# A change to a kernel

A Trainium2 kernel in Tile for eight cores. Each change is traced through the code before it is run; then its result is given, and at the end why.

## The inputs

From the reference program:

~~~python
kernel_name = 'mk_conv_seq_d1_conv_nhwc768_1cf10e'
_drawn_inputs = setup_float32
def setup_float32(seed: int = 0):
    np.random.seed(seed)
    _w = jnp.asarray
    def _rec_inputs():
        import jax
        import jax.numpy as jnp
        _gk = jax.random.key(0)
        x = -4.65e-05 + 0.9999 * jax.random.normal(jax.random.fold_in(_gk, 1), (1, 256, 256, 768), jnp.float32)
        return x
    x = _rec_inputs()
    def _L0_conv_setup():
        import jax, jax.numpy as jnp
        import numpy as np
        SPARSITY_THRESHOLD = 0.01
        HARD_THRESH_FRAC = 1.0
        def softshrink(x, lam):
            return jnp.where(x > lam, x - lam, jnp.where(x < -lam, x + lam, jnp.zeros_like(x)))
        def compl_mul_add_act(a, b, c):
            tmp = jnp.einsum('bxykis,kiot->stbxyko', a, b)
            real = tmp[0, 0] - tmp[1, 1]
            imag = tmp[1, 0] + tmp[0, 1]
            return jnp.stack([real, imag], axis=-1) + c
        key = jax.random.key(0)
        k = jax.random.split(key, 5)
        B, H, W, C = (1, 256, 256, 768)
        nb, bs, factor = (8, 96, 1)
        scale = 0.02
        return {'x': jax.random.normal(k[0], (B, H, W, C), dtype=jnp.float32), 'w1': scale * jax.random.normal(k[1], (nb, bs, bs * factor, 2), dtype=jnp.float32), 'b1': scale * jax.random.normal(k[2], (nb, bs * factor, 2), dtype=jnp.float32), 'w2': scale * jax.random.normal(k[3], (nb, bs * factor, bs, 2), dtype=jnp.float32), 'b2': scale * jax.random.normal(k[4], (nb, bs, 2), dtype=jnp.float32)}
    _L0_conv_all = _L0_conv_setup()
    _L0_conv_in = {k: v for k, v in _L0_conv_all.items() if k in ('w1', 'b1', 'w2', 'b2', )}
    del _L0_conv_all
    return {
        "x": x,
        "L0_conv_w1": _L0_conv_in["w1"],
        "L0_conv_b1": _L0_conv_in["b1"],
        "L0_conv_w2": _L0_conv_in["w2"],
        "L0_conv_b2": _L0_conv_in["b2"],
    }
def setup_float32(seed=0):
    import zlib
    import numpy as np
    out = dict(_drawn_inputs(seed))
    spreads = {}
    factors = {'L0_conv_b1': 8.0}
    for name, (base, spread) in spreads.items():
        noise = np.random.default_rng([zlib.crc32(name.encode()), seed]).standard_normal(out[name].shape)
        drawn = base * np.exp(spread * noise) if base else spread * noise
        out[name] = jnp.asarray(drawn.astype(out[name].dtype))
    for name, factor in factors.items():
        out[name] = (out[name] * factor).astype(out[name].dtype)
    return out
def setup_inputs():
    return {k: jnp.asarray(v).astype(jnp.bfloat16) for k, v in setup_float32(0).items()}
~~~

## The kernel

This version passes the check below.

~~~python
import numpy as np
from concourse import mybir, bass
from concourse.libnrt import PhysicalAddress, logical_to_physical_core_id, get_dma_mask_from_physical
BF = mybir.dt.bfloat16
F32 = mybir.dt.float32
ALU = mybir.AluOpType
ACT = mybir.ActivationFunctionType
LAM = 0.01
def input_shard_spec():
    return {}
def build_tables(p):
    h = np.arange(256)
    w = np.arange(128)
    m = np.arange(128)
    kh = np.arange(128) + 1
    th = 2 * np.pi / 256
    i16 = 1 / 16.0
    FH = np.zeros((256, 2, 128))
    FH[:, 0, :] = np.cos(th * np.outer(h, kh))
    FH[:, 1, :] = -np.sin(th * np.outer(h, kh))
    FH[:, 0, 127] = 1.0
    FH[:, 1, 127] = (-1.0) ** h
    FH *= i16
    kw = 2 * m + p
    C = np.cos(th * np.outer(w, kw))
    S = np.sin(th * np.outer(w, kw))
    sg = np.where(kw > 128, -1.0, 1.0)
    FW = np.zeros((2, 128, 2, 128))
    FW[0, :, 0] = C
    FW[0, :, 1] = -S * sg
    FW[1, :, 0] = S
    FW[1, :, 1] = C * sg
    FW *= i16
    kq = 2 * np.arange(64) + p
    Cq = np.cos(th * np.outer(w, kq))
    Sq = np.sin(th * np.outer(w, kq))
    FS = np.zeros((2, 128, 258))
    for r in range(2):
        FS[r, :, 64 * r:64 * r + 64] = Cq
        FS[r, :, 128 + 64 * r:128 + 64 * r + 64] = -Sq
        if p == 0:
            FS[r, :, 256 + r] = (-1.0) ** w
    FS *= i16
    wt = np.where((kw == 0) | (kw == 128), 1.0, 2.0)[:, None]
    Cm = C.T * wt
    Sm = S.T * wt
    IW = np.zeros((2, 128, 2, 128))
    IW[0, :, 0] = Cm
    IW[0, :, 1] = Sm
    IW[1, :, 0] = -Sm * sg[:, None]
    IW[1, :, 1] = Cm * sg[:, None]
    IW *= i16
    PM = np.zeros((2, 2, 128, 128))
    for mm in range(128):
        k = 2 * mm + p
        if k == 0:
            PM[0, 0, 0, mm] = 1.0
            PM[0, 1, 64, mm] = 1.0
        elif k < 128:
            PM[0, 0, mm, mm] = 0.5
            PM[1, 0, 64 + mm, mm] = -0.5
            PM[1, 1, mm, mm] = 0.5
            PM[0, 1, 64 + mm, mm] = 0.5
        elif k > 128:
            q = 128 - mm - p
            PM[0, 0, q, mm] = 0.5
            PM[1, 0, 64 + q, mm] = 0.5
            PM[1, 1, q, mm] = 0.5
            PM[0, 1, 64 + q, mm] = -0.5
    IH = np.zeros((2, 128, 256))
    IH[0] = np.cos(th * np.outer(kh, h))
    IH[1] = -np.sin(th * np.outer(kh, h))
    IH[0, 127] = 1.0
    IH[1, 127] = (-1.0) ** h
    IH *= i16
    SC = np.zeros((128, 10))
    if p == 0:
        lo = (np.arange(128) < 127) / 8.0
        hi = (np.arange(128) == 127) / 8.0
        for v in range(2):
            sv = 1.0 - 2.0 * v
            SC[:, v] = lo + sv * hi
            SC[:, 2 + v] = sv * lo
            SC[:, 4 + v] = -sv * lo
            SC[:, 6 + v] = sv * hi
        SC[:, 8] = -lo
    ID = 0.5 * np.eye(128)
    parts = dict(
        FH=np.concatenate([FH[:128].reshape(128, -1), FH[128:].reshape(128, -1)], 1),
        FW=np.concatenate([FW[0].reshape(128, -1), FW[1].reshape(128, -1)], 1),
        FS=np.concatenate([FS[0], FS[1]], 1),
        IW=np.concatenate([IW[0].reshape(128, -1), IW[1].reshape(128, -1)], 1),
        PM=PM.transpose(2, 0, 1, 3).reshape(128, -1),
        IH=np.concatenate([IH[0], IH[1]], 1),
        ID=ID,
        IQ=0.5 * ID,
        IN=-0.5 * ID,
        SC=SC,
    )
    offs, o = {}, 0
    for k, v in parts.items():
        offs[k] = (o, v.shape[1])
        o += v.shape[1]
    return np.concatenate(list(parts.values()), 1).astype(np.float32), offs
def phys_rank(arm, q):
    return logical_to_physical_core_id(arm.logical - arm.logical % 8 + q, arm.node_id_4, trn_type="TRN2")
def kernel(tc, ins, outs):
    nc = tc.nc
    out = outs[0]
    x = ins["x"]
    pid = nc.partition_id()
    par = pid // 4
    blk0 = pid % 4
    ET = mybir.EngineType
    GRP = [list(range(8))]
    WC = 8
    NCH = 128 // WC
    t0, offs = build_tables(0)
    t1, _ = build_tables(1)
    tab_d = nc.inline_tensor(np.stack([t0, t1]).astype(mybir.dt.np(BF)), name="dfttab")
    from contextlib import ExitStack
    with ExitStack() as es:
        def pool(name, bufs, stack=es, **kw):
            return stack.enter_context(tc.tile_pool(name=name, bufs=bufs, **kw))
        cst = pool("cst", 1)
        wrk = pool("wrk", 2)
        wk1 = pool("wk1", 1)
        ps = pool("ps", 4, space=bass.MemoryType.PSUM)
        bigA = pool("bigA", 1)
        es.enter_context(tc.manual_schedule(engines={ET.PE, ET.Activation, ET.DVE, ET.Pool, ET.SP}))
        U = [bigA.tile([128, 2, 128, 96], BF, name="U0"), None]
        def x_load(g, ht, w0, n, ld, eng):
            hs = slice(ht * 128, ht * 128 + 128)
            cs = slice(g * 384, g * 384 + 384)
            for wh in range(2):
                eng[wh].dma_start(out=ld[:, wh, :, :], in_=x[0, hs, bass.ds(pid * 16 + (wh * 128 + w0), n), cs])
        def x_fold(ld, F, n, ps_=(0, 1)):
            for p in ps_:
                nc.vector.tensor_tensor(F[:, 4 * p:4 * p + 4, :, :],
                                        ld[:, 0, :, :].rearrange("p w (b c) -> p b w c", b=4),
                                        ld[:, 1, :, :].rearrange("p w (b c) -> p b w c", b=4),
                                        ALU.add if p == 0 else ALU.subtract)
        with ExitStack() as early:
            eld = pool("eld", 4, early)
            efo = pool("efo", 2, early)
            lds = []
            for ht in range(2):
                for u in range(2):
                    ld = eld.tile([128, 2, 8, 384], BF, name="ld")
                    x_load(0, ht, 8 * u, 8, ld, (nc.sync, nc.scalar))
                    lds.append(ld)
            tab = cst.tile([128, t0.shape[1]], BF, name="tab")
            FO = offs["FW"][0]
            nc.sync.dma_start(out=tab[:, 0:FO], in_=tab_d[bass.ds(par, 1), :, 0:FO].rearrange("a p f -> (a p) f"))
            def T(name):
                o, n = offs[name]
                return tab[:, o:o + n]
            FH = T("FH").rearrange("p (t q) -> p t q", t=2)
            FW = T("FW").rearrange("p (r q) -> p r q", r=2)
            FS = T("FS").rearrange("p (r q) -> p r q", r=2)
            IW = T("IW").rearrange("p (r q) -> p r q", r=2)
            PM = T("PM").rearrange("p (a r w) -> p a r w", a=2, r=2)
            IH = T("IH").rearrange("p (r h) -> p r h", r=2)
            ID, IQ, IN = T("ID"), T("IQ"), T("IN")
            scal = cst.tile([128, 10], F32, name="scal")
            neglam = cst.tile([128, 1], F32, name="neglam")
            nc.vector.memset(neglam[:], -LAM)
            Xt = [cst.tile([97, 4, 2, 128], BF, name=f"X{i}") for i in range(3)]
            OA = [cst.tile([128, 2, 512], BF, name=f"OA{i}") for i in range(2)]
            OB = [cst.tile([65, 2, 512], BF, name=f"OB{i}") for i in range(2)]
            Et = cst.tile([97, 2, 2, 128], BF, name="Et")
            for t in Xt:
                nc.gpsimd.memset(t[96:97, :, 0, :], 1.0)
            for t in OB:
                nc.gpsimd.memset(t[64:65, :, :], 1.0)
            nc.gpsimd.memset(Et[96:97, 0, :, :], 1.0)
            with tc.collective(replica_groups=GRP, shared_outs=[U[0][:]], sems=2, alternate_barrier_sems=True) as cc:
                incs = []
                for ht in range(2):
                    F = efo.tile([128, 8, 16, 96], BF, name="F")
                    for u in range(2):
                        x_fold(lds[2 * ht + u], F[:, :, 8 * u:8 * u + 8, :], 8)
                    incs.append(cc.remote_dma_broadcast_einops(
                        U[0][:, ht].rearrange("p (r w) c -> p r (w c)", r=8), F[:].rearrange("p s w c -> p s (w c)"),
                        remote_sem=cc.sems[ht], rearrange="R P S F -> S P R F"))
                for ht in range(2):
                    cc.wait_inc(cc.sems[ht], incs[ht], acquire=[U[0][:, ht]])
            Wt = []
            for g in range(2):
                W = []
                W += [cst.tile([97, 2, 96], BF, name=f"wa_{g}"), cst.tile([96, 2, 96], BF, name=f"wb_{g}")]
                W += [cst.tile([128, 2, 96], BF, name=f"wA_{g}"), cst.tile([65, 2, 96], BF, name=f"wB_{g}")]
                W.append(cst.tile([96, 2, 96], BF, name=f"wn_{g}"))
                Wt.append(W)
        raws = []
        def const_load(rp):
            nc.scalar.dma_start(out=tab[:, FO:], in_=tab_d[bass.ds(par, 1), :, FO:].rearrange("a p f -> (a p) f"))
            for g in range(2):
                blk = blk0 + 4 * g
                raw1 = rp.tile([96, 192], BF, name=f"raw1{g}")
                raw2 = rp.tile([96, 192], BF, name=f"raw2{g}")
                rb = rp.tile([97, 192], BF, name=f"rb{g}")
                nc.scalar.dma_start(out=raw1[:], in_=ins["L0_conv_w1"][bass.ds(blk, 1)].rearrange("a i o t -> (a i) (o t)"))
                nc.scalar.dma_start(out=raw2[:], in_=ins["L0_conv_w2"][bass.ds(blk, 1)].rearrange("a i o t -> (a i) (o t)"))
                nc.scalar.dma_start(out=rb[96:97, :], in_=ins["L0_conv_b1"][bass.ds(blk, 1)].rearrange("a o t -> a (o t)"))
                nc.scalar.dma_start(out=rb[64:65, :], in_=ins["L0_conv_b2"][bass.ds(blk, 1)].rearrange("a o t -> a (o t)"))
                raws.append((raw1, raw2, rb))
        def const_prep():
            nc.vector.tensor_copy(scal[:], T("SC"))
            for g in range(2):
                raw1, raw2, rb = raws[g]
                wa, wb, wA, wB, wn = Wt[g]
                rv = raw1[:].rearrange("p (o t) -> p t o", t=2)
                nc.vector.tensor_copy(wa[0:96, :, :], rv)
                nc.vector.tensor_copy(wa[96:97, :, :], rb[96:97, :].rearrange("p (o t) -> p t o", t=2))
                nc.vector.tensor_scalar_mul(wb[:, 0, :], rv[:, 1, :], -1.0)
                nc.vector.tensor_copy(wb[:, 1, :], rv[:, 0, :])
                rv = raw2[:].rearrange("p (o t) -> p t o", t=2)
                nc.vector.tensor_copy(wA[0:96, :, :], rv)
                for src, dst in ((0, wA[96:128]), (32, wB[0:32]), (64, wB[32:64])):
                    nc.vector.tensor_scalar_mul(dst[:, 0, :], rv[src:src + 32, 1, :], -1.0)
                    nc.vector.tensor_copy(dst[:, 1, :], rv[src:src + 32, 0, :])
                nc.vector.tensor_copy(wB[64:65, :, :], rb[64:65, :].rearrange("p (o t) -> p t o", t=2))
                nc.vector.tensor_scalar_mul(wn[:], wb[:], -1.0)
        bigB = pool("bigB", 1)
        U[1] = bigB.tile([128, 2, 128, 96], BF, name="U1")
        buf = bigB.tile([128, 128, 2, 96], BF, name="buf")
        def evac(eng, dst, src):
            if eng == "A":
                nc.scalar.copy(dst, src)
            else:
                nc.vector.tensor_copy(dst, src)
        def compute_steps(g):
            u_ = U[g]
            w1a, w1b, w2A, w2B, w1n = (t[:].rearrange("p t o -> p (t o)") for t in Wt[g])
            steps = []
            def stepA(i):
                c0 = 4 * i
                P = ps.tile([128, 1024], F32, name="P")
                for c in range(4):
                    for ht in range(2):
                        po = P[:, c * 256:(c + 1) * 256]
                        if g == 0:
                            nc.tensor.matmul(po, u_[:, ht, :, c0 + c], FH[:, ht, :], start=(ht == 0), stop=(ht == 1))
                        else:
                            nc.tensor.matmul(po.rearrange("p (q v) -> p v q", v=2)[:, 1 - ht], u_[:, ht, :, c0 + c],
                                             FH[:, 0, :].rearrange("p (q v) -> p v q", v=2)[:, 1 - ht], start=True, stop=True)
                evac("A" if (i % 4 if g else i % 2 == 0) else "V", buf[:, :, :, c0:c0 + 4], P[:].rearrange("p (c r s) -> p s r c", c=4, r=2))
            for i in range(24):
                steps.append((1.05 if g == 0 else 0.75, lambda i=i: stepA(i)))
            order = [31] + list(range(31))
            def stB(k):
                grp = order[k]
                X = Xt[k % 3]
                P = ps.tile([128, 1024], F32, name="P")
                for j in range(4):
                    s = grp * 4 + j
                    rh = FS if s == 127 else FW
                    for r in range(2):
                        nc.tensor.matmul(P[0:96, j * 256:(j + 1) * 256], buf[:, s, r, :], rh[:, r, 0:256], start=(r == 0), stop=(r == 1))
                nc.scalar.copy(X[0:96].rearrange("p j r m -> p (j r m)"), P[0:96, :])
                n = 3 if grp == 31 else 4
                (nc.gpsimd if g == 0 else nc.vector).tensor_copy(Et[0:96, :, :, grp * 4:grp * 4 + n],
                               X[0:96].rearrange("p j r (a m) -> p r a j m", a=2)[:, :, :, 0:n, 0])
                if grp == 31:
                    PX = ps.tile([128, 1024], F32, name="P")
                    for r in range(2):
                        nc.tensor.matmul(PX[0:96, 0:2], buf[:, 127, r, :], FS[:, r, 256:258], start=(r == 0), stop=(r == 1))
                    nc.scalar.copy(Et[0:96, 0, :, 127], PX[0:96, 0:2])
                    nc.vector.memset(Et[0:96, 1, :, 127], 0.0)
            def stC1A(q):
                PA = ps.tile([128, 2, 512], F32, name="P")
                for h in range(2):
                    nc.tensor.matmul(PA[:, h, :], w1a[:, 0:128], Xt[(2 * q + h) % 3][0:97, :, 0, :], start=True, stop=False)
                    nc.tensor.matmul(PA[:, h, :], w1b[:, 0:128], Xt[(2 * q + h) % 3][0:96, :, 1, :], start=False, stop=True)
                nc.scalar.activation(OA[q % 2][:], PA[:], ACT.Relu)
            def stC1B(q):
                PB = ps.tile([128, 1024], F32, name="P")
                for r, w in enumerate((w1a, w1b)):
                    for h in range(2):
                        nc.tensor.matmul(PB[64 * h:64 * h + 64, 0:512], w[:, 128:192], Xt[(2 * q + h) % 3][0:97 - r, :, r, :],
                                         start=(r == 0), stop=(r == 1), tile_position=(0, 64 * h))
                nc.scalar.activation(OB[q % 2][0:64, 0, :], PB[0:64, 0:512], ACT.Relu)
                if g == 0 or q % 2:
                    nc.vector.tensor_scalar_max(OB[q % 2][0:64, 1, :], PB[64:128, 0:512], 0.0)
                else:
                    nc.scalar.activation(OB[q % 2][0:64, 1, :], PB[64:128, 0:512], ACT.Relu)
            def c2_shrink(oa, ob, slots, dst):
                P2 = ps.tile([128, 2, 512], F32, name="P")
                n = len(slots)
                for j, sl in enumerate(slots):
                    po = P2[:, j // 2, (j % 2) * 192:(j % 2) * 192 + 192]
                    nc.tensor.matmul(po, oa[:, sl], w2A, start=True, stop=False)
                    nc.tensor.matmul(po, ob[:, sl], w2B, start=False, stop=True)
                nb = (n + 1) // 2
                src = P2[:, 0:nb, 0:384]
                tt = wrk.tile([128, 2, 384], BF, name="tt")
                nc.scalar.activation(tt[:, 0:nb, :], src, ACT.Relu, bias=neglam[:, 0:1])
                nc.vector.scalar_tensor_tensor(dst, src, LAM, tt[:, 0:nb, :], ALU.add, ALU.min)
            def stC2(k):
                grp = order[k]
                c2_shrink(OA[k // 2 % 2][:, k % 2, :], OB[k // 2 % 2][:, k % 2, :], [slice(j * 128, j * 128 + 128) for j in range(4)],
                          buf[:, grp * 4:grp * 4 + 4, :, :].rearrange("p (b j) r c -> p b (j r c)", b=2))
            def perm():
                P = ps.tile([128, 1024], F32, name="P")
                for ro in range(2):
                    for r in range(2):
                        nc.tensor.matmul(P[:, ro * 96:ro * 96 + 96], PM[:, r, ro, :], buf[:, 127, r, :], start=(r == 0), stop=(r == 1))
                nc.scalar.copy(buf[:, 127, :, :].rearrange("p r c -> p (r c)"), P[:, 0:192])
            def stepBC(q, h):
                if q + 1 < 16:
                    stB(2 * q + 2 + h)
                if h == 0 and 0 <= q < 16:
                    stC1A(q)
                    stC1B(q)
                if q >= 1:
                    stC2(2 * q - 2 + h)
                if q == 2 and h == 1:
                    perm()
                if q == 16 and h == 1:
                    stX1()
                    stX2()
            for q in range(-1, 17):
                for h in range(2):
                    t = (1.6 if h == 0 and 0 <= q < 16 else 0) + (1.05 if q < 15 else 0) + (0.8 if q >= 1 else 0)
                    steps.append((t, lambda q=q, h=h: stepBC(q, h)))
            eb = wk1.tile([128, 2, 192], BF, name="eb")
            S = wk1.tile([128, 2, 2, 96], BF, name="S")
            st = wk1.tile([128, 96], BF, name="st")
            def stX1():
                PC = ps.tile([128, 2, 512], F32, name="P")
                for t, cs in enumerate((slice(0, 128), slice(128, 192))):
                    po = PC[0:cs.stop - cs.start, t, 0:256]
                    nc.tensor.matmul(po, w1a[:, cs], Et[0:97, 0].rearrange("p a s -> p (a s)"), start=True, stop=False)
                    nc.tensor.matmul(po, w1n[:, cs], Et[0:96, 1].rearrange("p a s -> p (a s)"), start=False, stop=True)
                nc.scalar.activation(OA[0][:, 0, 0:256], PC[:, 0, 0:256], ACT.Relu)
                nc.scalar.activation(OB[0][0:64, 0, 0:256], PC[0:64, 1, 0:256], ACT.Relu)
            def stX2():
                ext = wrk.tile([128, 2, 384], BF, name="tt")[:, 0:1, :]
                c2_shrink(OA[0][:, 0, :], OB[0][:, 0, :], [slice(0, 128), slice(128, 256)], ext)
                ev = ext[:, 0, :].rearrange("p (a r c) -> p a r c", a=2, r=2)
                for v in range(2):
                    sc = lambda i: scal[:, i:i + 1]
                    nc.vector.tensor_scalar_mul(st[:], ev[:, 1, 0, :], sc(2 + v))
                    nc.vector.scalar_tensor_tensor(S[:, 0, v, :], ev[:, 0, 0, :], sc(v), st[:], ALU.mult, ALU.add)
                    nc.vector.tensor_scalar_mul(st[:], ev[:, 1, 1, :], sc(4 + v))
                    nc.vector.scalar_tensor_tensor(st[:], ev[:, 0, 1, :], sc(8), st[:], ALU.mult, ALU.add)
                    nc.vector.scalar_tensor_tensor(S[:, 1, v, :], ev[:, 1, 0, :], sc(6 + v), st[:], ALU.mult, ALU.add)
            def stX3():
                PE_ = ps.tile([128, 1024], F32, name="P")
                for ht in range(2):
                    for r in range(2):
                        nc.tensor.matmul(PE_[:, ht * 192:ht * 192 + 192], IH[:, r, ht * 128:ht * 128 + 128],
                                         S[:, r].rearrange("p v c -> p (v c)"), start=(r == 0), stop=(r == 1))
                nc.scalar.copy(eb[:].rearrange("p t f -> p (t f)"), PE_[:, 0:384])
            def stX4(ht, w0):
                u = u_[:, ht, w0:w0 + 32, :].rearrange("p (a v) c -> p a (v c)", v=2)
                e = eb[:, ht:ht + 1, :].to_broadcast([128, 16, 192])
                nc.vector.tensor_tensor(u, u, e, ALU.add)
            def stepD(i):
                c0 = 4 * i
                P = ps.tile([128, 1024], F32, name="P")
                for c in range(4):
                    for r in range(2):
                        nc.tensor.matmul(P[:, c * 256:(c + 1) * 256], buf[:, :, r, c0 + c], IW[:, r, :], start=(r == 0), stop=(r == 1))
                evac("V" if (g == 0 and i > 10 and i % 2 == 0) else "A", buf[:, :, :, c0:c0 + 4], P[:].rearrange("p (c r w) -> p w r c", c=4, r=2))
                if i == 1:
                    stX3()
                if g == 0 and 2 <= i < 10:
                    stX4((i - 2) // 4, ((i - 2) % 4) * 32)
            for i in range(24):
                steps.append((1.05, lambda i=i: stepD(i)))
            def stepE(i):
                ht, w0 = i // 16, (i % 16) * 8
                via_pe = i % 2 == 1
                P = ps.tile([128, 2, 512], F32, name="P")
                for j in range(2):
                    for r in range(2):
                        nc.tensor.matmul(P[:, j, 0:384], IH[:, r, ht * 128:ht * 128 + 128], buf[:, w0 + 4 * j:w0 + 4 * j + 4, r, :], start=(r == 0), stop=(r == 1 and not via_pe))
                    if via_pe:
                        nc.tensor.matmul(P[:, j, 0:384], ID, u_[:, ht, w0 + 4 * j:w0 + 4 * j + 4, :], start=False, stop=True)
                u = u_[:, ht, w0:w0 + 8, :].rearrange("p (j w) c -> p j (w c)", j=2)
                if via_pe:
                    nc.scalar.copy(u, P[:, :, 0:384])
                else:
                    nc.vector.scalar_tensor_tensor(u, u, 0.5, P[:, :, 0:384], ALU.mult, ALU.add)
            def stepE2(i):
                w0 = i * 8
                Ps = []
                for ht in range(2):
                    P = ps.tile([128, 2, 512], F32, name="P")
                    for j in range(2):
                        ws = slice(w0 + 4 * j, w0 + 4 * j + 4)
                        for r in range(2):
                            nc.tensor.matmul(P[:, j, 0:384], IH[:, r, ht * 128:ht * 128 + 128], buf[:, ws, r, :], start=(r == 0), stop=False)
                        nc.tensor.matmul(P[:, j, 0:384], ID, eb[:, ht:ht + 1, :].to_broadcast([128, 2, 192]), start=False, stop=False)
                        nc.tensor.matmul(P[:, j, 0:384], IQ, u_[:, 0, ws, :], start=False, stop=False)
                        nc.tensor.matmul(P[:, j, 0:384], IN if ht else IQ, u_[:, 1, ws, :], start=False, stop=True)
                    Ps.append(P)
                for ht in range(2):
                    nc.scalar.copy(u_[:, ht, w0:w0 + 8, :].rearrange("p (j w) c -> p j (w c)", j=2), Ps[ht][:, :, 0:384])
            if g == 1:
                for i in range(16):
                    steps.append((3.0, lambda i=i: stepE2(i)))
                return steps
            for i in range(32):
                steps.append((0.94, lambda i=i: stepE(i)))
            return steps
        def prefetch_steps(ld_pool, f_pool):
            st = {}
            def ld(u):
                st[u] = []
                for ht in range(2):
                    t = ld_pool.tile([128, 2, 4, 384], BF, name=f"pld{ht}")
                    x_load(1, ht, 4 * u, 4, t, (nc.scalar if u == 0 else nc.sync,) * 2)
                    st[u].append(t)
            def fold1(u, ht, p):
                if p == 0:
                    st[u, ht] = f_pool.tile([128, 8, 4, 96], BF, name=f"pF{ht}")
                x_fold(st[u][ht], st[u, ht][:], 4, (p,))
            def fold2a(u, hf):
                if hf == 0:
                    st[u, 2] = f_pool.tile([128, 8, 4, 96], BF, name="pE")
                hs = slice(4 * hf, 4 * hf + 4)
                nc.vector.tensor_tensor(st[u, 2][:, hs], st[u, 0][:, hs], st[u, 1][:, hs], ALU.add)
            def fold2b(u, hf):
                hs = slice(4 * hf, 4 * hf + 4)
                nc.vector.tensor_tensor(st[u, 1][:, hs], st[u, 0][:, hs], st[u, 1][:, hs], ALU.subtract)
                if hf == 0:
                    return
                dst = [U[1][:, ht].rearrange("p (r v w) c -> p v r (w c)", r=8, v=4)[:, u] for ht in range(2)]
                with tc.collective(replica_groups=GRP, shared_outs=dst, sems=2, alternate_barrier_sems=True) as cc:
                    incs = [cc.remote_dma_broadcast_einops(dst[ht], f[:].rearrange("p s w c -> p s (w c)"),
                                                           remote_sem=cc.sems[ht], rearrange="R P S F -> S P R F")
                            for ht, f in enumerate((st[u, 2], st[u, 1]))]
                    for ht in range(2):
                        cc.wait_inc(cc.sems[ht], incs[ht], acquire=[dst[ht]])
            out_ = []
            for u in range(4):
                out_ += [lambda u=u: ld(u)]
                out_ += [lambda u=u, ht=ht, p=p: fold1(u, ht, p) for ht in range(2) for p in range(2)]
                out_ += [lambda u=u, hf=hf: fold2a(u, hf) for hf in range(2)]
                out_ += [lambda u=u, hf=hf: fold2b(u, hf) for hf in range(2)]
            return out_
        prev = []
        slots = []
        oring = []
        def next_o():
            oring.append(oring.pop(0))
            return oring[-1]
        def butterfly(f, O, g, ht, w0, rv):
            u_ = U[g]
            op = ALU.add if f == 0 else ALU.subtract
            (nc.gpsimd if g == 0 else nc.vector).tensor_tensor(O[:, :, 0, :], u_[:, ht, w0:w0 + WC, :], rv[:, 3, :].rearrange("p (w c) -> p w c", c=96), op)
            nc.vector.tensor_tensor(O[:, :, 1:4, :].rearrange("p w b c -> p b w c"),
                                    rv[:, 0:3, :].rearrange("p b (w c) -> p b w c", c=96),
                                    rv[:, 4:7, :].rearrange("p b (w c) -> p b w c", c=96), op)
            nc.sync.dma_start(
                out=out[0, ht * 128:ht * 128 + 128, f * 128 + w0:f * 128 + w0 + WC, g * 384:(g + 1) * 384],
                in_=O.rearrange("p w b c -> p w (b c)"))
        def gather(g, ks, rcv):
            chunks = []
            for k in ks:
                ht, w0 = (k // NCH, (k % NCH) * WC) if g == 0 else (k % 2, (k // 2) * WC)
                chunks.append((g, ht, w0, rcv(g, k)))
            lasts = [(f, c) for c in prev for f in range(2)]
            prev[:] = chunks
            if lasts:
                O = next_o()
            with tc.collective(replica_groups=GRP, shared_outs=[c[3] for c in chunks], sems=len(chunks),
                               alternate_barrier_sems=True, stream=f"g{ks[0] // len(ks) % 2}") as cc:
                for arm in tc.SwitchCoreId([ET.Pool, ET.DVE, ET.SP], n=128):
                    r = arm.logical % 8
                    dphys = phys_rank(arm, 0)
                    if r == 0:
                        if lasts:
                            butterfly(lasts[0][0], O, *lasts[0][1])
                        cc.wait_entry_barrier(synchronizes=[])
                        n = sum(bin(get_dma_mask_from_physical(phys_rank(arm, q), dphys)).count("1") for q in range(1, 8))
                        for c, recv in zip(chunks, cc.sems):
                            cc.wait_inc(recv, n, acquire=[c[3]])
                    else:
                        pa = PhysicalAddress.from_phys(dphys)
                        mask = get_dma_mask_from_physical(int(arm) % 128, dphys)
                        for (_, ht, w0, rv), recv in zip(chunks, cc.sems):
                            z = U[g][:, ht, w0:w0 + WC, :].rearrange("p w c -> p (w c)")
                            cc.remote_dma(rv[:, r - 1, :], z, remote_sem=recv, pid=pa.pnc, routing_id=pa.rid, dma_engine_mask=mask)
            finish_rest(lasts[1:])
        def finish_rest(lasts):
            for f, c in lasts:
                O = next_o()
                for arm in tc.SwitchCoreId([ET.Pool, ET.DVE, ET.SP] if c[0] == 0 else [ET.DVE, ET.SP], n=128):
                    if arm.logical % 8 == 0:
                        butterfly(f, O, *c)
        def recv_slot(g, k):
            u0 = U[0][:].rearrange("p t w c -> p (t w c)")
            if g == 0 and k == 0:
                for i in range(2):
                    slots.append(rcv.tile([128, 7, WC * 96], BF, name=f"rv{i}")[:])
                    oring.append(rcv.tile([128, WC, 4, 96], BF, name=f"O{i}")[:])
            if g == 0 and k in (7, 18):
                o = 0 if k == 7 else 11 * 768
                oring.insert(0, u0[:, o:o + 3072].rearrange("p (w b c) -> p w b c", w=WC, b=4))
            if g == 0 and k in (14, 25) or g == 1 and k == 0:
                o = 768 * (22 if g else 4 if k == 14 else 15)
                slots.insert(0, u0[:, o:o + 5376].rearrange("p (r f) -> p r f", r=7))
            slot = slots.pop(0)
            slots.append(slot)
            return slot
        s0 = compute_steps(0)
        nE = len(s0) - 32
        with ExitStack() as pre:
            pf = prefetch_steps(pool("pld", 1, pre), pool("pfo", 1, pre))
            erw = pool("erw", 1, pre)
            for i in range(nE):
                s0[i][1]()
                if i == 1:
                    const_load(erw)
                if i == 16:
                    const_prep()
                if pf and (i == 20 or i >= 26):
                    pf.pop(0)()
        with ExitStack() as gat:
            rcv = pool("rcv", 1, gat)
            s1 = compute_steps(1)
            todo = [(t, f) for t, f in s0[nE:]] + s1[:len(s1) - 16]
            total = sum(t for t, _ in todo)
            period = (total - 4.0) / 32.0
            when = [2.7 + period * i for i in range(32)]
            t, k = 0.0, 0
            for dt, f in todo:
                f()
                t += dt
                while k < 32 and t >= when[k]:
                    gather(0, [k], recv_slot)
                    k += 1
            while k < 32:
                gather(0, [k], recv_slot)
                k += 1
            for i, (dt, f) in enumerate(s1[len(s1) - 16:]):
                f()
                if i >= 1:
                    gather(1, [2 * i - 2, 2 * i - 1], recv_slot)
            gather(1, [30, 31], recv_slot)
            finish_rest([(f, c) for c in prev for f in range(2)])
~~~

## The check

Each version is built for the chip and then run in the instruction-level simulator with its race detector on. The run must end, and the outputs must be finite and agree with the reference within bounds. A version can fail by a data race, a semaphore race, a deadlock, NaN or inf, wrong values, a read of memory that it has not written, or a refusal by the build. The simulator fills memory that was never written with NaN and refuses most reads of bytes that still belong to an earlier tile. Tile gives a tile its slot at its first write; tiles of one tag take their slots in the order in which the code first writes them, while other ready work may be reordered; a deadlock over slots is found when the kernel is built.

## Change 1, to the kernel above

~~~diff
--- before.py
+++ after.py
@@ -123,7 +123,7 @@
         def pool(name, bufs, stack=es, **kw):
             return stack.enter_context(tc.tile_pool(name=name, bufs=bufs, **kw))
         cst = pool("cst", 1)
-        wrk = pool("wrk", 2)
+        wrk = pool("wrk", 3)
         wk1 = pool("wk1", 1)
         ps = pool("ps", 4, space=bass.MemoryType.PSUM)
         bigA = pool("bigA", 1)
@@ -163,8 +163,7 @@
             IH = T("IH").rearrange("p (r h) -> p r h", r=2)
             ID, IQ, IN = T("ID"), T("IQ"), T("IN")
             scal = cst.tile([128, 10], F32, name="scal")
-            neglam = cst.tile([128, 1], F32, name="neglam")
-            nc.vector.memset(neglam[:], -LAM)
+            ct = cst.tile([128, 2, 384], BF, name="ct")
             Xt = [cst.tile([97, 4, 2, 128], BF, name=f"X{i}") for i in range(3)]
             OA = [cst.tile([128, 2, 512], BF, name=f"OA{i}") for i in range(2)]
             OB = [cst.tile([65, 2, 512], BF, name=f"OB{i}") for i in range(2)]
@@ -192,23 +191,18 @@
                 W += [cst.tile([128, 2, 96], BF, name=f"wA_{g}"), cst.tile([65, 2, 96], BF, name=f"wB_{g}")]
                 W.append(cst.tile([96, 2, 96], BF, name=f"wn_{g}"))
                 Wt.append(W)
-        raws = []
-        def const_load(rp):
-            nc.scalar.dma_start(out=tab[:, FO:], in_=tab_d[bass.ds(par, 1), :, FO:].rearrange("a p f -> (a p) f"))
-            for g in range(2):
-                blk = blk0 + 4 * g
-                raw1 = rp.tile([96, 192], BF, name=f"raw1{g}")
-                raw2 = rp.tile([96, 192], BF, name=f"raw2{g}")
-                rb = rp.tile([97, 192], BF, name=f"rb{g}")
-                nc.scalar.dma_start(out=raw1[:], in_=ins["L0_conv_w1"][bass.ds(blk, 1)].rearrange("a i o t -> (a i) (o t)"))
-                nc.scalar.dma_start(out=raw2[:], in_=ins["L0_conv_w2"][bass.ds(blk, 1)].rearrange("a i o t -> (a i) (o t)"))
-                nc.scalar.dma_start(out=rb[96:97, :], in_=ins["L0_conv_b1"][bass.ds(blk, 1)].rearrange("a o t -> a (o t)"))
-                nc.scalar.dma_start(out=rb[64:65, :], in_=ins["L0_conv_b2"][bass.ds(blk, 1)].rearrange("a o t -> a (o t)"))
-                raws.append((raw1, raw2, rb))
-        def const_prep():
-            nc.vector.tensor_copy(scal[:], T("SC"))
-            for g in range(2):
-                raw1, raw2, rb = raws[g]
+        def const_load():
+            nc.gpsimd.dma_start(out=tab[:, FO:], in_=tab_d[bass.ds(par, 1), :, FO:].rearrange("a p f -> (a p) f"))
+        def weights(g, rp):
+            blk = blk0 + 4 * g
+            raw1 = rp.tile([96, 192], BF, name="raw1")
+            raw2 = rp.tile([96, 192], BF, name="raw2")
+            rb = rp.tile([97, 192], BF, name="rb")
+            nc.gpsimd.dma_start(out=raw1[:], in_=ins["L0_conv_w1"][bass.ds(blk, 1)].rearrange("a i o t -> (a i) (o t)"))
+            nc.gpsimd.dma_start(out=raw2[:], in_=ins["L0_conv_w2"][bass.ds(blk, 1)].rearrange("a i o t -> (a i) (o t)"))
+            nc.gpsimd.dma_start(out=rb[96:97, :], in_=ins["L0_conv_b1"][bass.ds(blk, 1)].rearrange("a o t -> a (o t)"))
+            nc.gpsimd.dma_start(out=rb[64:65, :], in_=ins["L0_conv_b2"][bass.ds(blk, 1)].rearrange("a o t -> a (o t)"))
+            def prep():
                 wa, wb, wA, wB, wn = Wt[g]
                 rv = raw1[:].rearrange("p (o t) -> p t o", t=2)
                 nc.vector.tensor_copy(wa[0:96, :, :], rv)
@@ -222,6 +216,7 @@
                     nc.vector.tensor_copy(dst[:, 1, :], rv[src:src + 32, 0, :])
                 nc.vector.tensor_copy(wB[64:65, :, :], rb[64:65, :].rearrange("p (o t) -> p t o", t=2))
                 nc.vector.tensor_scalar_mul(wn[:], wb[:], -1.0)
+            return prep
         bigB = pool("bigB", 1)
         U[1] = bigB.tile([128, 2, 128, 96], BF, name="U1")
         buf = bigB.tile([128, 128, 2, 96], BF, name="buf")
@@ -245,7 +240,7 @@
                         else:
                             nc.tensor.matmul(po.rearrange("p (q v) -> p v q", v=2)[:, 1 - ht], u_[:, ht, :, c0 + c],
                                              FH[:, 0, :].rearrange("p (q v) -> p v q", v=2)[:, 1 - ht], start=True, stop=True)
-                evac("A" if (i % 4 if g else i % 2 == 0) else "V", buf[:, :, :, c0:c0 + 4], P[:].rearrange("p (c r s) -> p s r c", c=4, r=2))
+                evac("A" if (g or i % 2 == 0) else "V", buf[:, :, :, c0:c0 + 4], P[:].rearrange("p (c r s) -> p s r c", c=4, r=2))
             for i in range(24):
                 steps.append((1.05 if g == 0 else 0.75, lambda i=i: stepA(i)))
             order = [31] + list(range(31))
@@ -281,7 +276,7 @@
                         nc.tensor.matmul(PB[64 * h:64 * h + 64, 0:512], w[:, 128:192], Xt[(2 * q + h) % 3][0:97 - r, :, r, :],
                                          start=(r == 0), stop=(r == 1), tile_position=(0, 64 * h))
                 nc.scalar.activation(OB[q % 2][0:64, 0, :], PB[0:64, 0:512], ACT.Relu)
-                if g == 0 or q % 2:
+                if g == 0:
                     nc.vector.tensor_scalar_max(OB[q % 2][0:64, 1, :], PB[64:128, 0:512], 0.0)
                 else:
                     nc.scalar.activation(OB[q % 2][0:64, 1, :], PB[64:128, 0:512], ACT.Relu)
@@ -295,8 +290,9 @@
                 nb = (n + 1) // 2
                 src = P2[:, 0:nb, 0:384]
                 tt = wrk.tile([128, 2, 384], BF, name="tt")
-                nc.scalar.activation(tt[:, 0:nb, :], src, ACT.Relu, bias=neglam[:, 0:1])
-                nc.vector.scalar_tensor_tensor(dst, src, LAM, tt[:, 0:nb, :], ALU.add, ALU.min)
+                nc.scalar.copy(tt[:, 0:nb, :], src)
+                nc.vector.tensor_scalar(ct[:, 0:nb, :], tt[:, 0:nb, :], -LAM, LAM, ALU.max, ALU.min)
+                nc.vector.tensor_tensor(dst, tt[:, 0:nb, :], ct[:, 0:nb, :], ALU.subtract)
             def stC2(k):
                 grp = order[k]
                 c2_shrink(OA[k // 2 % 2][:, k % 2, :], OB[k // 2 % 2][:, k % 2, :], [slice(j * 128, j * 128 + 128) for j in range(4)],
@@ -325,8 +321,8 @@
                     t = (1.6 if h == 0 and 0 <= q < 16 else 0) + (1.05 if q < 15 else 0) + (0.8 if q >= 1 else 0)
                     steps.append((t, lambda q=q, h=h: stepBC(q, h)))
             eb = wk1.tile([128, 2, 192], BF, name="eb")
-            S = wk1.tile([128, 2, 2, 96], BF, name="S")
-            st = wk1.tile([128, 96], BF, name="st")
+            S = ct[:, 0, :].rearrange("p (r v c) -> p r v c", r=2, v=2)
+            st = ct[:, 1, 0:96]
             def stX1():
                 PC = ps.tile([128, 2, 512], F32, name="P")
                 for t, cs in enumerate((slice(0, 128), slice(128, 192))):
@@ -341,11 +337,11 @@
                 ev = ext[:, 0, :].rearrange("p (a r c) -> p a r c", a=2, r=2)
                 for v in range(2):
                     sc = lambda i: scal[:, i:i + 1]
-                    nc.vector.tensor_scalar_mul(st[:], ev[:, 1, 0, :], sc(2 + v))
-                    nc.vector.scalar_tensor_tensor(S[:, 0, v, :], ev[:, 0, 0, :], sc(v), st[:], ALU.mult, ALU.add)
-                    nc.vector.tensor_scalar_mul(st[:], ev[:, 1, 1, :], sc(4 + v))
-                    nc.vector.scalar_tensor_tensor(st[:], ev[:, 0, 1, :], sc(8), st[:], ALU.mult, ALU.add)
-                    nc.vector.scalar_tensor_tensor(S[:, 1, v, :], ev[:, 1, 0, :], sc(6 + v), st[:], ALU.mult, ALU.add)
+                    nc.vector.tensor_scalar_mul(st, ev[:, 1, 0, :], sc(2 + v))
+                    nc.vector.scalar_tensor_tensor(S[:, 0, v, :], ev[:, 0, 0, :], sc(v), st, ALU.mult, ALU.add)
+                    nc.vector.tensor_scalar_mul(st, ev[:, 1, 1, :], sc(4 + v))
+                    nc.vector.scalar_tensor_tensor(st, ev[:, 0, 1, :], sc(8), st, ALU.mult, ALU.add)
+                    nc.vector.scalar_tensor_tensor(S[:, 1, v, :], ev[:, 1, 0, :], sc(6 + v), st, ALU.mult, ALU.add)
             def stX3():
                 PE_ = ps.tile([128, 1024], F32, name="P")
                 for ht in range(2):
@@ -512,12 +508,16 @@
         with ExitStack() as pre:
             pf = prefetch_steps(pool("pld", 1, pre), pool("pfo", 1, pre))
             erw = pool("erw", 1, pre)
+            const_load()
+            prep = weights(0, erw)
             for i in range(nE):
                 s0[i][1]()
-                if i == 1:
-                    const_load(erw)
-                if i == 16:
-                    const_prep()
+                if i == 14:
+                    nc.vector.tensor_copy(scal[:], T("SC"))
+                    prep()
+                    prep = weights(1, erw)
+                if i == 24:
+                    prep()
                 if pf and (i == 20 or i >= 26):
                     pf.pop(0)()
         with ExitStack() as gat:
~~~

### Trace

1. The hunks in order.
   - Pool `wrk`: bufs 2 to 3 (tag `tt`).
   - `neglam` and its memset leave; `ct` `[128, 2, 384]` BF enters `cst`.
   - `const_load`/`const_prep` become `const_load()` and `weights(g, rp)`, which returns `prep`. The DMAs move from the scalar queue to the gpsimd queue. Tags `raw10/raw11`, `raw20/raw21`, `rb0/rb1` become `raw1`, `raw2`, `rb`. The `scal` copy moves out.
   - `stepA` evacuation for g=1: always ScalarE.
   - `stC1B` second half for g=1: always ScalarE.
   - `c2_shrink`: a copy, a clamp and a subtract replace Relu-with-bias and add/min.
   - `S` and `st` become views of `ct`, and `stX2` drops `st[:]`.
   - Step loop: loads before step 0, `scal`, prep(0) and weights(1) after step 14, prep(1) after step 24.

2. Does the new shrink compute the same function? `tt` is the value rounded to BF. `ct = min(max(tt, -0.01), 0.01)`, then `dst = tt - ct`.
   - For 0.05 this gives 0.04, for 0.005 it gives 0, and for -0.05 it gives -0.04, the reference's softshrink.
   - `ct` rounds 0.01 to about 0.01001, an error near 1e-5. Rounding `tt` costs about 2^-9 relative. `dst` is BF anyway and is later added to an input of order 1. Values hold.
   - Operands: ScalarE reads PSUM `src` `[128, nb, 384]` and writes SBUF. VectorE then sees SBUF BF only, and the two inputs of `tensor_tensor` both start at partition 0, so the two-quadrant hang in the Trainium skill's VectorE page does not apply. Legal.

3. Does the `S`/`st` alias lose data? `ct[:, 0, :]` has 384 elements = 2·2·96, so the rearrange fits; `st` is 96 elements of row 1.
   - At q=16, h=1, `stC2(31)` runs first, then `stX1`, then `stX2`. Inside `stX2`, `c2_shrink` with n=2 gives nb=1, so `ct[:, 0:1]` is written and consumed into `ext`. Only then do the v loops write `S` and `st`.
   - They read `ev`, a view of `ext`, which is a different `tt` tile. The four `S` writes (r=0,1; v=0,1) cover all 384 elements.
   - `stX3` at `stepD(1)` reads `S`, and no `c2_shrink` lies between. The g=1 steps follow `s0[nE:]`, and nE cuts off only the 32 `stepE`, so g=0's `stX3` precedes g=1's first clamp. Tile tracks that write-after-read on `ct`. Closed.

4. Can `tt` deadlock with `ext`? In `c2_shrink` the inner `tt` is first written by `nc.scalar.copy`, and `ext` by the subtract. Two tiles are live and three slots exist. No cycle.

5. Who writes the constants before their reads?
   - `const_load()` writes `tab[:, FO:]`, disjoint from the earlier `tab[:, 0:FO]`. `FH` alone lies below FO=512, and `stepA` needs only that. `T("SC")` is read after step 14, behind the DMA's dependency.
   - `prep` for g=0 reads `raw1`, `raw2`, `rb[96:97]` and `rb[64:65]`, all loaded. `wn` negates `wb` after both halves are written.
   - `weights(1, erw)` takes the same three slots again, with bufs 1. Its DMAs wait for prep(0)'s VectorE reads, which are already emitted. prep(1) after step 24 waits for those DMAs.
   - VectorE's prep(0) does not depend on Pool work behind weights(1), so no cycle forms. The first g=0 use of `wa` is `stC1A(0)` at step 26; prep(0) came after step 14. The closure keeps its own `raw1`, because each call binds fresh names. Closed.

6. The evacuation and Relu moves shift two jobs to ScalarE, which may read PSUM. Each writes the same bytes with the same function. `neglam` has no remaining reader.

7. Does SBUF still hold everything? Two scopes need sums, per partition in bytes.
   - `tab`: 5·512 + 516 + 3·128 + 10 = 3470 elements, 6940 B (6944 padded to 32).
   - Rest of `cst`: `scal` 64 padded, `Xt` 3·2048 = 6144, `OA` 4096, `OB` 4096, `Et` 1024, ten weight tiles of 384 = 3840, `ct` 1536. With `tab`, `cst` = 26744 after adding `OA`, `OB` and the others; this sum is checked in step 8.
   - `wrk`: 3·1536 = 4608. `wk1`: `eb` 768. `bigA` 49152. `bigB`: 49152 + 49152 = 98304.
   - Scope `pre`: `pld` 2·6144 = 12288, `pfo` 3·6144 = 18432, `erw` 3·384 = 1152; 31872.
   - Scope `gat`: `rv0`, `rv1` at 7·768·2 = 10752 each, 21504; `O0`, `O1` at 6144 each, 12288; 33792.

8. Correction of the `cst` sum: 6944 + 64 + 6144 + 4096 + 4096 + 1024 + 3840 + 1536 = 27744.
   - Long-lived total: 27744 + 4608 + 768 + 49152 + 98304 = 180576.
   - With `pre`: 212448. With `gat`: 214368.
   - The Trainium skill's SBUF page gives 224 KiB active less a 16 KiB DMA-descriptor scratch, about 208 KiB, which is 212992 B. `pre` fits with 544 B over; `gat` is 1376 B too large.

9. Does the same count fit the passing version?
   - `cst` without `ct` and with `neglam` padded to 32 is 26240. `wrk` is 3072. `wk1` is 768 + 768 + 192 = 1728. Long-lived: 26240 + 3072 + 1728 + 147456 = 178496.
   - With its `pre` (30720 + 2304 = 33024): 211520. With `gat`: 212288, 704 B below 212992.
   - So the formula agrees with a build that passes. The long-lived growth is +1536 (`ct`) - 32 (`neglam`) + 1536 (third `tt`) - 960 (`S`, `st`) = 2080 B, more than the 704 B left. The 1152 B saved in `erw` belong to `pre` and do not help `gat`.

10. Could lifetimes rescue `gat`? `cst`, `wrk`, `wk1`, `bigA` and `bigB` are entered on the outer stack and stay open. `pre` closes before `gat` opens and is already excluded. `early` closed before `bigB`. The extra receive slots and `O` buffers taken from `u0` are views of `U[0]` and cost nothing. Even without any padding, the overrun of about 1.3 KiB remains. Some doubt stays only because the page writes the limit as "≈208 KiB".

11. Weighing: the shrink arithmetic, the `ct` alias, the reused `raw` slots and the queue moves all close. The one fault is space: opening `rcv` beside `wrk` with three slots and `ct` needs 214368 B against 212992 B. It is met while building and holds on every schedule. The forecast is that the build refuses the kernel for lack of SBUF.

Verdict before the run: the build refuses it (chance of passing: 24 in 100).

### Result

The version was refused by the build.

~~~text
ValueError: Not enough space for pool "rcv" with 33 kb per partition, max_allocated=0 in MemoryType.SB. There was 31.5 kb per partition left
Pool allocated at kernel.py:135
~~~

## Trying a fix

Step 8 found it: pool `rcv` asks 33 kb (33792 B, `gat`), and the message leaves 31.5 kb, so 1.5 kb is missing. A repair must free that in long-lived pools; clamping inside `dst` and keeping `S`, `st` and `eb` in idle `OA[1]` spares the third `tt`.

~~~diff
--- before.py
+++ after.py
@@ -125,5 +125,4 @@
         cst = pool("cst", 1)
         wrk = pool("wrk", 3)
-        wk1 = pool("wk1", 1)
         ps = pool("ps", 4, space=bass.MemoryType.PSUM)
         bigA = pool("bigA", 1)
@@ -164,5 +163,4 @@
             ID, IQ, IN = T("ID"), T("IQ"), T("IN")
             scal = cst.tile([128, 10], F32, name="scal")
-            ct = cst.tile([128, 2, 384], BF, name="ct")
             Xt = [cst.tile([97, 4, 2, 128], BF, name=f"X{i}") for i in range(3)]
             OA = [cst.tile([128, 2, 512], BF, name=f"OA{i}") for i in range(2)]
@@ -292,6 +290,6 @@
                 tt = wrk.tile([128, 2, 384], BF, name="tt")
                 nc.scalar.copy(tt[:, 0:nb, :], src)
-                nc.vector.tensor_scalar(ct[:, 0:nb, :], tt[:, 0:nb, :], -LAM, LAM, ALU.max, ALU.min)
-                nc.vector.tensor_tensor(dst, tt[:, 0:nb, :], ct[:, 0:nb, :], ALU.subtract)
+                nc.vector.tensor_scalar(dst, tt[:, 0:nb, :], -LAM, LAM, ALU.max, ALU.min)
+                nc.vector.tensor_tensor(dst, tt[:, 0:nb, :], dst, ALU.subtract)
             def stC2(k):
                 grp = order[k]
@@ -321,7 +319,7 @@
                     t = (1.6 if h == 0 and 0 <= q < 16 else 0) + (1.05 if q < 15 else 0) + (0.8 if q >= 1 else 0)
                     steps.append((t, lambda q=q, h=h: stepBC(q, h)))
-            eb = wk1.tile([128, 2, 192], BF, name="eb")
-            S = ct[:, 0, :].rearrange("p (r v c) -> p r v c", r=2, v=2)
-            st = ct[:, 1, 0:96]
+            eb = OA[1][:, 1, 128:512].rearrange("p (t f) -> p t f", t=2)
+            S = OA[1][:, 0, 0:384].rearrange("p (r v c) -> p r v c", r=2, v=2)
+            st = OA[1][:, 1, 0:96]
             def stX1():
                 PC = ps.tile([128, 2, 512], F32, name="P")
@@ -349,5 +347,5 @@
                         nc.tensor.matmul(PE_[:, ht * 192:ht * 192 + 192], IH[:, r, ht * 128:ht * 128 + 128],
                                          S[:, r].rearrange("p v c -> p (v c)"), start=(r == 0), stop=(r == 1))
-                nc.scalar.copy(eb[:].rearrange("p t f -> p (t f)"), PE_[:, 0:384])
+                nc.scalar.copy(eb.rearrange("p t f -> p (t f)"), PE_[:, 0:384])
             def stX4(ht, w0):
                 u = u_[:, ht, w0:w0 + 32, :].rearrange("p (a v) c -> p a (v c)", v=2)
~~~

Removing `ct` and the `eb` tile frees 1536 + 768 = 2304 B; by the message, 34560 B then face 33792 B. `stC2(31)` is the last reader of `OA[1]` before `stX2`, and g=0's last `eb` read in `stepD(9)` precedes g=1's `stC1A(1)`. For g=1 nothing rewrites `OA[1]` later. The in-place subtract stays on VectorE at equal addresses. The remaining risk is a second fault in the moved loads. Chance of passing: 85 in 100.

The patched version passed the check.

The run bears out the space cause: `rcv` now opens and no second fault showed, though the patched version was not run on a chip. The patch cures the fault for the check and keeps three `tt` slots, but gives up `ct`, so the clamp too now waits for readers of `dst`. No run tested its hunks singly. "A repair must free that in long-lived pools" is too strong: a smaller `rcv` would also do.

## Why change 1 failed

The deciding rule is capacity per partition: a pool must fit beside every pool still open. The space left comes from the message, in a figure that may be rounded, while the Trainium skill's SBUF page gives about 208 KiB in all.

Before the change, the smaller long-lived pools protected these lines. Counted back from the message's rounded figure, about 544 B stayed spare at the same point, and the growth of 2080 B used that up.

On a chip. The build refuses this version, so no program exists and nothing reaches a chip.

The trace in hindsight. The forecast was right. Steps 7 to 10 decided it, by the pool sum for scope `gat`.
- Step 7, "`cst` = 26744": the sum is 27744, as step 8 corrects.
- Step 8, "`gat` is 1376 B too large": by the message about 1536 B. The trace's 212992 B limit is about 160 B high, since 180576 + 32256 = 212832. No printed line shows where those bytes go. Its `pre` margin "544 B" becomes about 384.
- Step 9, "704 B left": about 544.
- Step 10, "about 1.3 KiB": about 1.5 KiB.
- Step 11 repeats "212992 B", for about 212832.

The result settles step 10's doubt about "≈208 KiB". The refused version did not run, so it tests none of steps 2 to 6. The patched version did run and passed with the shrink's values, the reused `raw` slots, the moved loads and the ScalarE evacuations of steps 2, 5 and 6 in it. The patched version does not test step 3's alias on `ct`, since the patch moved `S` and `st` to `OA[1]`.

To carry over. When a change adds a constant tile or a buffer to a pool that stays open, add up every scope that opens inside that pool's lifetime, because bytes saved in an earlier scope do not help a later one.
